# A change to a kernel

A Trainium2 kernel in Tile for eight cores. Each change is traced through the code before it is run; then its result is given, and at the end why.

## The inputs

From the reference program:

~~~python
kernel_name = 'mk_prb_d1_jaxref_r4_a3a1dd'
~~~

The reference program's inputs, by name, type and shape, before any split over the cores:

~~~text
L0_attn_x: bfloat16 [2, 2048, 256]
L0_attn_Wqk_t: bfloat16 [256, 256]
L0_attn_Wv_t: bfloat16 [256, 256]
L0_attn_Wo_t: bfloat16 [256, 256]
L0_attn_tau_t: bfloat16 [16, 1, 1]
L0_attn_Wqk_c: bfloat16 [256, 256]
L0_attn_Wv_c: bfloat16 [256, 256]
L0_attn_Wo_c: bfloat16 [256, 256]
L0_attn_tau_c: bfloat16 [8, 1, 1]
L0_attn_ln1_w: bfloat16 [256]
L0_attn_ln1_b: bfloat16 [256]
L0_attn_ln2_w: bfloat16 [256]
L0_attn_ln2_b: bfloat16 [256]
L0_attn_gamma1: bfloat16 [256]
L0_attn_gamma2: bfloat16 [256]
L0_ffn_router_W: bfloat16 [256, 8]
L0_ffn_router_b: bfloat16 [8]
L0_ffn_W1: bfloat16 [8, 256, 1024]
L0_ffn_b1: bfloat16 [8, 1024]
L0_ffn_W2: bfloat16 [8, 1024, 256]
L0_ffn_b2: bfloat16 [8, 256]
~~~

## The kernel

This version passes the check below.

~~~python
import concourse.bass as bass
import concourse.tile as tile
from concourse import mybir
from concourse.libnrt import logical_to_physical_core_id
from concourse.masks import make_identity
from concourse.kernels.custom_comms.operand import get_peer_info
dt = mybir.dt
BF, F32 = dt.bfloat16, dt.float32
A = mybir.AluOpType
AF = mybir.ActivationFunctionType
AX = mybir.AxisListType
EPS = 1e-5
ALL = [list(range(8))]
def input_shard_spec():
    head4 = ("core_b", "hbm")
    return {
        "L0_attn_Wqk_t": (None, head4),
        "L0_attn_Wv_t": (None, head4),
        "L0_attn_tau_t": (head4, None, None),
    }
def kernel(tc, ins, outs):
    nc = tc.nc
    V, S, G, PE, SY = nc.vector, nc.scalar, nc.gpsimd, nc.tensor, nc.sync
    out = outs[0]
    x = ins["L0_attn_x"]
    from contextlib import ExitStack
    es = ExitStack()
    with es:
        cst = es.enter_context(tc.sbuf_pool(name="cst", bufs=1))
        wk = es.enter_context(tc.sbuf_pool(name="wk", bufs=2))
        ep = es.enter_context(tc.sbuf_pool(name="ep", bufs=7))
        wpl = es.enter_context(tc.sbuf_pool(name="wpl", bufs=6))
        dr = es.enter_context(tc.tile_pool(name="dram", bufs=1, space=bass.MemoryType.DRAM))
        sp_ = es.enter_context(tc.psum_pool(name="sps", bufs=3))
        op_ = es.enter_context(tc.psum_pool(name="ops", bufs=1))
        mp_ = es.enter_context(tc.psum_pool(name="mps", bufs=1))
        def ct(shape, dtype, name):
            return cst.tile(shape, dtype, name=name)
        wide = [True]
        def misc():
            if wide[0]:
                return sp_.tile([128, 1024], F32, name="sm", tag="s")[:, 0:512]
            return mp_.tile([128, 512], F32, name="misc", tag="misc")[:]
        def miscb():
            if wide[0]:
                return sp_.tile([128, 2048], BF, name="smb", tag="s")[:, 0:1024]
            return mp_.tile([128, 1024], BF, name="miscb", tag="misc")[:]
        es.enter_context(tc.manual_schedule(engines={mybir.EngineType.PE, mybir.EngineType.Activation}))
        S.preload_act_table_set("natural_log_exp_and_others")
        idf = ct([128, 128], F32, "idf")
        make_identity(nc, idf[:])
        idb = ct([128, 128], BF, "idb")
        V.tensor_copy(idb[:], idf[:])
        warm = ct([128, 512], BF, "warm")
        V.memset(warm[:], 0.0)
        pid = SY.partition_id()
        bsel = pid // 4
        wq = ct([128, 2, 64], BF, "wq")
        S.dma_start(out=wq[:], in_=ins["L0_attn_Wqk_t"].rearrange("(k p) c -> p k c", p=128))
        wv = ct([128, 2, 64], BF, "wv")
        S.dma_start(out=wv[:], in_=ins["L0_attn_Wv_t"].rearrange("(k p) c -> p k c", p=128))
        vec8 = ct([8, 128], BF, "vec8")
        for i, n in enumerate(("ln1_w", "ln1_b", "ln2_w", "ln2_b")):
            S.dma_start(out=vec8[2 * i:2 * i + 2], in_=ins["L0_attn_" + n].rearrange("(k p) -> k p", p=128))
        tau4 = ct([128, 4], BF, "tau4")
        S.dma_start(out=tau4[:], in_=ins["L0_attn_tau_t"].rearrange("h a b -> (a b) h").broadcast_to([128, 4]))
        xt = [ct([128, 4, 256], BF, f"xt{P}") for P in range(4)]
        xv = x.rearrange("b (q c2 P t) d -> b P c2 t q d", q=4, c2=2, P=4, t=64)
        for P in range(4):
            for c2 in range(2):
                SY.dma_start(out=xt[P][64 * c2:64 * c2 + 64], in_=xv[bass.ds(bsel, 1), P, c2][0])
        xo = ct([128, 4, 256], BF, "xo")
        xv2 = x.rearrange("b (c P t) d -> b c t P d", c=8, P=4, t=64)
        for b in range(2):
            SY.dma_start(out=xo[64 * b:64 * b + 64], in_=xv2[b, bass.ds(pid, 1)][0])
        rw = ct([128, 2, 8], BF, "rw")
        SY.dma_start(out=rw[:], in_=ins["L0_ffn_router_W"].rearrange("(k p) c -> p k c", p=128))
        rb = ct([128, 8], BF, "rb")
        SY.dma_start(out=rb[:], in_=ins["L0_ffn_router_b"].rearrange("(o c) -> o c", o=1).broadcast_to([128, 8]))
        b1r = ct([64, 128], BF, "b1r")
        SY.dma_start(out=b1r[:], in_=ins["L0_ffn_b1"].rearrange("e (f p) -> (e f) p", p=128))
        b2 = ct([8, 256], BF, "b2")
        SY.dma_start(out=b2[:], in_=ins["L0_ffn_b2"][:, :])
        wqc = ct([128, 2, 256], BF, "wqc")
        SY.dma_start(out=wqc[:], in_=ins["L0_attn_Wqk_c"].rearrange("(k p) c -> p k c", p=128))
        wvc = ct([128, 2, 256], BF, "wvc")
        SY.dma_start(out=wvc[:], in_=ins["L0_attn_Wv_c"].rearrange("(k p) c -> p k c", p=128))
        woc = ct([128, 2, 256], BF, "woc")
        SY.dma_start(out=woc[:], in_=ins["L0_attn_Wo_c"].rearrange("(k p) c -> p k c", p=128))
        gam1 = ct([128, 256], BF, "gam1")
        SY.dma_start(out=gam1[:], in_=ins["L0_attn_gamma1"].rearrange("(o c) -> o c", o=1).broadcast_to([128, 256]))
        gam2 = ct([128, 256], BF, "gam2")
        SY.dma_start(out=gam2[:], in_=ins["L0_attn_gamma2"].rearrange("(o c) -> o c", o=1).broadcast_to([128, 256]))
        tauc = ct([128, 2], BF, "tauc")
        tcv = ins["L0_attn_tau_c"].rearrange("(v k) a b -> k (a b) v", k=4)
        for k in range(4):
            SY.dma_start(out=tauc[32 * k:32 * k + 32], in_=tcv[k].broadcast_to([32, 2]), allow_slow_non_contiguous=True)
        wo = ct([128, 4, 256], BF, "wo")
        V.memset(wo[:], 0.0)
        wov = ins["L0_attn_Wo_t"].rearrange("(R h d) c -> h d R c", h=4, d=16)
        for h in range(4):
            SY.dma_start(out=wo[32 * h:32 * h + 16], in_=wov[h])
        wps = misc()
        for _ in range(24):
            PE.matmul(wps, lhsT=warm[:, 0:128], rhs=warm[:], start=True, stop=True)
        def rsq(out_ap, in_ap):
            t = wk.tile([128, 4], F32, name="rsqt")
            n = in_ap.shape[1]
            S.activation(t[:, 0:n], in_ap, AF.Ln)
            S.activation(out_ap, t[:, 0:n], AF.Exp, scale=-0.5)
        pv = miscb()
        PE.transpose(pv[:, 0:8], vec8[:], idb[0:8, 0:8])
        lnv = ct([128, 8], F32, "lnv")
        V.tensor_copy(lnv[:], pv[:, 0:8])
        def lnc(i, k):
            return lnv[:, 2 * i + k:2 * i + k + 1]
        lb1 = ct([128, 2, 128], BF, "lb1")
        lb2 = ct([128, 2, 128], BF, "lb2")
        for k in range(2):
            V.tensor_copy(lb1[:, k, :], lnc(1, k).broadcast_to([128, 128]))
            V.tensor_copy(lb2[:, k, :], lnc(3, k).broadcast_to([128, 128]))
        pb = misc()
        for k in range(2):
            PE.matmul(pb[:, 0:64], lhsT=lb1[:, k, :], rhs=wv[:, k, :], start=(k == 0), stop=(k == 1))
        vb = ct([128, 64], F32, "vb")
        V.tensor_copy(vb[:], pb[:, 0:64])
        LT, RT, VA, LR = [], [], [], []
        for P in range(4):
            LR.append(ct([128, 1024], BF, f"LR{P}"))
            LT.append(LR[P][:, 0:512])
            RT.append(LR[P][:, 512:1024])
            VA.append(ct([128, 4, 4, 32], BF, f"VA{P}"))
            G.memset(VA[P][:, :, :, 16:32], 1.0)
        Lx = [ct([128, 4, 4, 32], BF, f"Lx{i}") for i in range(2)]
        Rx = [ct([128, 4, 4, 32], BF, f"Rx{i}") for i in range(2)]
        for i in range(2):
            G.memset(Lx[i][:, :, :, 16:32], 0.0)
            G.memset(Rx[i][:, :, :, 16:32], 0.0)
            G.memset(Lx[i][:, :, :, 19:22], 1.0)
            G.memset(Rx[i][:, :, :, 16:19], 1.0)
        wp = ct([128, 2, 128], BF, "wp")
        def build_wp():
            stau = ct([128, 4], F32, "stau")
            V.tensor_scalar(stau[:], tau4[:], 1e-18, 0.5, op0=A.max, op1=A.mult)
            S.activation(stau[:], stau[:], AF.Ln)
            S.activation(stau[:], stau[:], AF.Exp, scale=0.5)
            for k in range(2):
                V.scalar_tensor_tensor(
                    wp[:, k, 0:64].rearrange("p (h d) -> p h d", d=16),
                    wq[:, k, :].rearrange("p (h d) -> p h d", d=16), lnc(0, k),
                    stau[:].unsqueeze(2).broadcast_to([128, 4, 16]), op0=A.mult, op1=A.mult)
                V.tensor_scalar(wp[:, k, 64:128], wv[:, k, :], lnc(0, k), None, op0=A.mult)
        def prep(P):
            st = wk.tile([128, 4, 6], F32, name="st")
            mv = wk.tile([128, 4, 2], F32, name="mv")
            for q in range(4):
                V.bn_stats(st[:, q, :], xt[P][:, q, :])
                V.bn_aggr(mv[:, q, :], st[:, q, :])
            sc = wk.tile([128, 4], F32, name="sc")
            V.tensor_scalar(sc[:], mv[:, :, 1], 1.0 + EPS, EPS * EPS + EPS, op0=A.mult, op1=A.add)
            yield -1
            rsq(sc[:], sc[:])
            nm = wk.tile([128, 4], F32, name="nm")
            V.scalar_tensor_tensor(nm[:], mv[:, :, 0], -1.0, sc[:], op0=A.mult, op1=A.mult)
            z = wk.tile([128, 4, 256], BF, name="z")
            for q in range(4):
                (V if P == 0 and q < 3 else G).tensor_scalar(z[:, q, :], xt[P][:, q, :], sc[:, q:q + 1], nm[:, q:q + 1],
                                                  op0=A.mult, op1=A.add)
            yield -1
            pz = miscb()
            for q in range(4):
                for k in range(2):
                    PE.transpose(pz[:, k * 512 + q * 128:k * 512 + q * 128 + 128], z[:, q, k * 128:k * 128 + 128], idb[:])
            zT = wk.tile([128, 2, 512], BF, name="zT")
            V.tensor_copy(zT[:].rearrange("p k t -> p (k t)"), pz)
            yield 1
            pr = misc()
            for q in range(4):
                for k in range(2):
                    PE.matmul(pr[:, q * 128:q * 128 + 128], lhsT=zT[:, k, q * 128:q * 128 + 128], rhs=wp[:, k, :],
                              start=(k == 0), stop=(k == 1))
            prv = pr.rearrange("p (q c h d) -> p q c h d", q=4, c=2, h=4)
            L, R = Lx[P % 2], Rx[P % 2]
            V.tensor_copy(L[:, :, :, 0:16], prv[:, :, 0])
            sq = wk.tile([128, 16, 16], F32, name="sq")
            Lv = L[:].rearrange("p q h d -> p (q h) d")
            Rv = R[:].rearrange("p q h d -> p (q h) d")
            G.tensor_copy(Rv[:, :, 0:16], Lv[:, :, 0:16])
            V.tensor_tensor(sq[:], Lv[:, :, 0:16], Lv[:, :, 0:16], op=A.mult)
            q2 = wk.tile([128, 16], F32, name="q2")
            V.tensor_reduce(q2[:], sq[:], axis=AX.X, op=A.add)
            V.tensor_scalar(Lv[:, :, 16], q2[:], -0.5, None, op0=A.mult)
            r1 = wk.tile([128, 16], F32, name="r1")
            V.scalar_tensor_tensor(r1[:], q2[:], -0.5, Lv[:, :, 16], op0=A.mult, op1=A.subtract)
            V.tensor_copy(Lv[:, :, 17], r1[:])
            V.tensor_tensor(Lv[:, :, 18], r1[:], Lv[:, :, 17], op=A.subtract)
            V.tensor_copy(Rv[:, :, 19:22], Lv[:, :, 16:19])
            V.tensor_tensor(VA[P][:, :, :, 0:16], prv[:, :, 1],
                            vb[:].rearrange("p (h d) -> p h d", h=4).unsqueeze(1).broadcast_to([128, 4, 4, 16]), op=A.add)
            yield 2
            pl = miscb()
            for q in range(4):
                PE.transpose(pl[:, q * 128:q * 128 + 128], L[:, q].rearrange("p h d -> p (h d)"), idb[:])
            for q in range(4):
                PE.transpose(pl[:, 512 + q * 128:512 + q * 128 + 128], R[:, q].rearrange("p h d -> p (h d)"), idb[:])
            V.tensor_copy(LR[P][:], pl)
        qcb = ct([128, 256], F32, "qcb")
        vcb = ct([128, 2], F32, "vcb")
        wqc2 = ct([128, 2, 256], BF, "wqc2")
        wvc2 = ct([128, 2, 256], BF, "wvc2")
        ones = ct([128, 128], F32, "ones")
        i32 = ct([128, 32], F32, "i32")
        tcs = ct([128, 4], F32, "tcs")
        def tailw():
            for R4 in range(4):
                V.tensor_mul(wo[:, R4, :], wo[:, R4, :], gam1[:])
            pb2 = misc()
            for k in range(2):
                PE.matmul(pb2[:, 0:256], lhsT=lb2[:, k, :], rhs=wqc[:, k, :], start=(k == 0), stop=(k == 1))
            V.tensor_copy(qcb[:], pb2[:, 0:256])
            yield 1
            pb3 = misc()
            for m in range(2):
                for k in range(2):
                    PE.matmul(pb3[:, m:m + 1], lhsT=wvc[:, k, m * 128:m * 128 + 128], rhs=lb2[:, k, 0:1],
                              start=(k == 0), stop=(k == 1))
            V.tensor_copy(vcb[:], pb3[:, 0:2])
            for k in range(2):
                V.tensor_scalar(wqc2[:, k, :], wqc[:, k, :], lnc(2, k), None, op0=A.mult)
                V.tensor_scalar(wvc2[:, k, :], wvc[:, k, :], lnc(2, k), None, op0=A.mult)
                V.tensor_mul(woc[:, k, :], woc[:, k, :], gam2[:])
            yield 1
            for b in range(2):
                V.tensor_scalar(tcs[:, 2 * b:2 * b + 2], tauc[:], 2048.0 ** -0.5, None, op0=A.mult)
            V.tensor_copy(i32[0:32, :], idf[0:32, 0:32])
            for k in range(1, 4):
                V.tensor_copy(i32[32 * k:32 * k + 32, :], idf[32 * k:32 * k + 32, 32 * k:32 * k + 32])
            V.memset(ones[:], 0.0)
            for k in range(4):
                V.memset(ones[32 * k:32 * k + 32, 32 * k:32 * k + 32], 1.0)
        NB, NO, SL = 16, 7, 64
        W1, W2 = ins["L0_ffn_W1"], ins["L0_ffn_W2"]
        xn = ct([128, 4, 256], F32, "xn")
        xnb = ct([128, 4, 256], BF, "xnb")
        xnT = ct([128, 2, 512], F32, "xnT")
        base = ct([128, 4, 256], F32, "base")
        gate = ct([128, 4], F32, "gate")
        posi = ct([128, 4], dt.int32, "posi")
        b1T = ct([128, NB, 8], F32, "b1T")
        exi = ct([128, NO], dt.int32, "exi")
        XD = dr.tile([NB * SL, 256], BF, name="XD")
        YD = dr.tile([NB * SL, 256], BF, name="YD")
        zer = ct([128, 256], BF, "zer")
        G.memset(zer[:], 0.0)
        XDv = XD[:].rearrange("(n p) d -> p n d", p=128)
        YDv = YD[:].rearrange("(n p) d -> n p d", p=128)
        zero_dma = SY.dma_start(out=XDv, in_=zer[:].unsqueeze(1).broadcast_to([128, NB // 2, 256])).ins
        xg = ct([128, NB // 2, 256], BF, "xg")
        xgT = ct([128, NB // 2, 2, 128], BF, "xgT")
        i8 = ct([128, 8], F32, "i8")
        rk = ct([128, 8], F32, "rk")
        triu = ct([128, 128], BF, "triu")
        oneb = ct([128, 128], BF, "oneb")
        rwf = ct([128, 2, 8], F32, "rwf")
        G.iota(i8[:], pattern=[[1, 8]], base=0, channel_multiplier=0, allow_small_or_imprecise_dtypes=True)
        G.iota(rk[:], pattern=[[-1, 8]], base=8, channel_multiplier=0, allow_small_or_imprecise_dtypes=True)
        G.memset(oneb[:], 1.0)
        G.affine_select(out=triu[:], in_=oneb[:], pattern=[[1, 128]], compare_op=A.is_gt, fill=0.0, base=0, channel_multiplier=-1)
        wtiles = {}
        def wload(n):
            w1 = wpl.tile([128, 2, 1024], BF, name="w1", tag="w1")
            w2 = wpl.tile([128, 8, 256], BF, name="w2", tag="w2")
            if n < 8:
                SY.dma_start(out=w1[:], in_=W1[n].rearrange("(k p) f -> p k f", p=128))
                SY.dma_start(out=w2[:], in_=W2[n].rearrange("(f p) c -> p f c", p=128))
            else:
                r = SY.value_load(exi[0:1, n - 8:n - 7], min_val=0, max_val=7)
                SY.dma_start(out=w1[:], in_=W1.rearrange("e (k p) f -> e p k f", p=128)[bass.ds(r, 1)][0])
                SY.dma_start(out=w2[:], in_=W2.rearrange("e (f p) c -> e p f c", p=128)[bass.ds(r, 1)][0])
            wtiles[n] = (w1, w2)
        def b3(ap):
            return ap.unsqueeze(2).broadcast_to([128, 4, 8])
        def b4(ap):
            return ap.unsqueeze(1).broadcast_to([128, 4, 8])
        gd = ct([128, 4, 8], F32, "gd")
        sel = ct([128, NO, 8], F32, "sel")
        def router():
            st = wk.tile([128, 4, 6], F32, name="st")
            mv = wk.tile([128, 4, 2], F32, name="mv")
            for q in range(4):
                V.bn_stats(st[:, q, :], xo[:, q, :])
                V.bn_aggr(mv[:, q, :], st[:, q, :])
            so = ct([128, 4], F32, "so")
            V.tensor_scalar(so[:], mv[:, :, 1], EPS, None, op0=A.add)
            V.tensor_copy(rwf[:], rw[:])
            yield -1
            rsq(so[:], so[:])
            nmo = ct([128, 4], F32, "nmo")
            V.scalar_tensor_tensor(nmo[:], mv[:, :, 0], -1.0, so[:], op0=A.mult, op1=A.mult)
            for q in range(4):
                V.tensor_scalar(xn[:, q, :], xo[:, q, :], so[:, q:q + 1], nmo[:, q:q + 1], op0=A.mult, op1=A.add)
            for q in range(4):
                G.tensor_copy(xnb[:, q, :], xn[:, q, :])
            yield -1
            for k in range(2):
                pt = misc()
                for q in range(4):
                    PE.transpose(pt[:, q * 128:q * 128 + 128], xn[:, q, k * 128:k * 128 + 128], idf[:])
                V.tensor_copy(xnT[:, k, :], pt)
                yield 1
            lg = ct([128, 4, 8], F32, "lg")
            for q0_ in (0, 2):
                plg = misc()
                for q in (q0_, q0_ + 1):
                    for k in range(2):
                        PE.matmul(plg[:, q * 8:q * 8 + 8], lhsT=xnT[:, k, q * 128:q * 128 + 128], rhs=rwf[:, k, :],
                                  start=(k == 0), stop=(k == 1))
                V.tensor_tensor(lg[:, q0_:q0_ + 2, :], plg[:, q0_ * 8:q0_ * 8 + 16].rearrange("p (q e) -> p q e", e=8),
                                rb[:].unsqueeze(1).broadcast_to([128, 2, 8]), op=A.add)
                if q0_ == 0:
                    yield 1
            mx = ct([128, 4], F32, "mx")
            V.tensor_reduce(mx[:], lg[:], axis=AX.X, op=A.max)
            V.tensor_tensor(lg[:], lg[:], b3(mx[:]), op=A.subtract)
            sc8 = ct([128, 4, 8], F32, "sc8")
            V.scalar_tensor_tensor(sc8[:], lg[:], 0.0, b4(rk[:]), op0=A.is_ge, op1=A.mult)
            V.tensor_reduce(mx[:], sc8[:], axis=AX.X, op=A.max)
            oh = ct([128, 4, 8], F32, "oh")
            V.tensor_tensor(oh[:], sc8[:], b3(mx[:]), op=A.is_equal)
            ohb = ct([128, 4, 8], BF, "ohb")
            V.tensor_copy(ohb[:], oh[:])
            yield 2
            eg = ct([128, 4, 8], F32, "eg")
            S.activation(eg[:], lg[:], AF.Exp)
            gs = ct([128, 4], F32, "gs")
            V.tensor_reduce(gs[:], eg[:], axis=AX.X, op=A.add)
            V.reciprocal(gate[:], gs[:])
            V.tensor_tensor(gd[:], oh[:], b3(gate[:]), op=A.mult)
            pc = misc()
            for q in range(4):
                for q1_ in range(q + 1):
                    PE.matmul(pc[:, q * 8:q * 8 + 8], lhsT=(triu if q1_ == q else oneb)[:], rhs=ohb[:, q1_, :],
                              start=(q1_ == 0), stop=(q1_ == q))
            for q in range(4):
                PE.matmul(pc[:, 32:40], lhsT=oneb[:], rhs=ohb[:, q, :], start=(q == 0), stop=(q == 3))
            cm = ct([128, 5, 8], F32, "cm")
            V.tensor_copy(cm[:].rearrange("p a e -> p (a e)"), pc[:, 0:40])
            cnt = cm[:, 4, :]
            cum = [ct([128, 16], F32, f"cum{i}") for i in range(4)]
            for i in range(4):
                G.memset(cum[i][:, 0:8], 0.0)
            ext = cum[0][:, 8:16]
            V.tensor_scalar(ext, cnt, float(SL), None, op0=A.is_gt)
            for i in range(2, 8):
                V.scalar_tensor_tensor(ext, cnt, float(SL * i), ext, op0=A.is_gt, op1=A.add)
            for i, sh in enumerate((1, 2, 4)):
                V.tensor_tensor(cum[i + 1][:, 8:16], cum[i][:, 8:16], cum[i][:, 8 - sh:16 - sh], op=A.add)
            ob = cum[3][:, 7:16]
            exf = ct([128, NO], F32, "exf")
            t8 = ct([128, NO, 8], F32, "t8")
            V.tensor_tensor(t8[:], ob[:, 1:9].unsqueeze(1).broadcast_to([128, NO, 8]),
                            i8[:, 0:NO].unsqueeze(2).broadcast_to([128, NO, 8]), op=A.is_le)
            V.tensor_reduce(exf[:], t8[:], axis=AX.X, op=A.add)
            V.tensor_scalar(exf[:], exf[:], 7.0, None, op0=A.min)
            V.tensor_copy(exi[:], exf[:])
            V.tensor_tensor(sel[:], i8[:].unsqueeze(1).broadcast_to([128, NO, 8]),
                            exf[:].unsqueeze(2).broadcast_to([128, NO, 8]), op=A.is_equal)
            t4 = ct([128, 4, 8], F32, "t4")
            pk = ct([128, 4, 4], F32, "pk")
            V.tensor_tensor(t4[:], cm[:, 0:4, :], oh[:], op=A.mult)
            V.tensor_reduce(pk[:, 0, :], t4[:], axis=AX.X, op=A.add)
            V.tensor_tensor(t4[:], b4(ob[:, 0:8]), oh[:], op=A.mult)
            V.tensor_reduce(pk[:, 1, :], t4[:], axis=AX.X, op=A.add)
            V.tensor_tensor(t4[:], b4(i8[:]), oh[:], op=A.mult)
            V.tensor_reduce(pk[:, 2, :], t4[:], axis=AX.X, op=A.add)
            f1 = ct([128, 4], F32, "f1")
            V.tensor_scalar(f1[:], pk[:, 0, :], float(SL), None, op0=A.is_ge)
            g0 = ct([128, 4], F32, "g0")
            V.tensor_copy(g0[:], f1[:])
            for i in range(2, 8):
                V.scalar_tensor_tensor(f1[:], pk[:, 0, :], float(SL * i), f1[:], op0=A.is_ge, op1=A.add)
            bl = ct([128, 4], F32, "bl")
            V.scalar_tensor_tensor(bl[:], f1[:], 7.0, pk[:, 1, :], op0=A.add, op1=A.add)
            V.tensor_tensor(bl[:], bl[:], pk[:, 2, :], op=A.subtract)
            V.tensor_tensor(bl[:], bl[:], g0[:], op=A.mult)
            V.tensor_tensor(bl[:], bl[:], pk[:, 2, :], op=A.add)
            V.tensor_tensor(bl[:], bl[:], f1[:], op=A.subtract)
            V.scalar_tensor_tensor(bl[:], bl[:], float(SL), pk[:, 0, :], op0=A.mult, op1=A.add)
            V.tensor_copy(posi[:], bl[:])
            sync = mybir.DependencyInfo(mybir.DependencyClass.Sync, mybir.DependencyReason.DATA)
            sc_ = []
            for q in range(4):
                si = G.indirect_dma_start(out=XD[:], out_offset=bass.IndirectOffsetOnAxis(ap=posi[:, q:q + 1], axis=0),
                                          in_=xnb[:, q, :], in_offset=None).ins
                for o in sc_:
                    tc.declare_no_dep(si, o, reason="different rows")
                tc.add_manual_dep(si, zero_dma.name, sync, reason="rows are cleared first")
                sc_.append(si)
            rb_ = SY.dma_start(out=xg[:], in_=XDv).ins
            for si in sc_:
                tc.add_manual_dep(rb_, si.name, sync, reason="all rows are in place")
            for k in range(NO):
                wload(8 + k)
        def router_b():
            pb1 = miscb()
            PE.transpose(pb1[:, 0:64], b1r[:], idb[0:64, 0:64])
            V.tensor_copy(b1T[:, 0:8, :].rearrange("p e f -> p (e f)"), pb1[:, 0:64])
            tb = ct([128, 8, 8], F32, "tb")
            for k in range(NO):
                V.tensor_tensor(tb[:], b1T[:, 0:8, :].rearrange("p e f -> p f e"),
                                sel[:, k:k + 1, :].broadcast_to([128, 8, 8]), op=A.mult)
                V.tensor_reduce(b1T[:, 8 + k, :], tb[:], axis=AX.X, op=A.add)
            yield 1
            pgt = misc()
            for q in range(4):
                PE.transpose(pgt[0:8, q * 128:q * 128 + 128], gd[:, q, :], idf[:])
            gT = ct([8, 512], BF, "gT")
            V.tensor_copy(gT[:], pgt[0:8, :])
            yield 1
            for q2_ in range(2):
                pbb = misc()
                for i in range(2):
                    q = 2 * q2_ + i
                    PE.matmul(pbb[:, i * 256:i * 256 + 256], lhsT=gT[:, q * 128:q * 128 + 128], rhs=b2[:], start=True, stop=True)
                V.tensor_tensor(base[:, 2 * q2_:2 * q2_ + 2, :].rearrange("p q d -> p (q d)"), pbb,
                                xo[:, 2 * q2_:2 * q2_ + 2, :].rearrange("p q d -> p (q d)"), op=A.add)
                yield 1
        def moe():
            yield -6
            for n0 in (0, 4):
                px = miscb()
                for n in range(4):
                    for k in range(2):
                        PE.transpose(px[:, (2 * n + k) * 128:(2 * n + k) * 128 + 128],
                                     xg[:, n0 + n, k * 128:k * 128 + 128], idb[:])
                V.tensor_copy(xgT[:, n0:n0 + 4].rearrange("p n k t -> p (n k t)"), px)
                yield 1
            hTs = {}
            def up(n):
                w1, w2 = wtiles[n]
                hTs[n] = wk.tile([128, 8, SL], BF, name="hT", tag="hT", bufs=8)
                ph = misc()
                for f in range(8):
                    for k in range(2):
                        PE.matmul(ph[:, f * SL:f * SL + SL], lhsT=w1[:, k, f * 128:f * 128 + 128],
                                  rhs=xgT[:, n // 2, k, (n % 2) * SL:(n % 2) * SL + SL], start=(k == 0), stop=(k == 1))
                hb = wk.tile([128, 8, SL], BF, name="hb")
                V.tensor_tensor(hb[:], ph.rearrange("p (f t) -> p f t", f=8),
                                b1T[:, n, :].unsqueeze(2).broadcast_to([128, 8, SL]), op=A.add)
                V.tensor_scalar(hTs[n][:], hb[:], 0.0, None, op0=A.max)
            def down(ps):
                py = misc()
                ys = wk.tile([128, 2, 256], BF, name="ys")
                for i, p in enumerate(ps):
                    ns = [n for n in (2 * p, 2 * p + 1) if n < 8 + NO]
                    for f in range(8):
                        for n in ns:
                            j = n % 2
                            PE.matmul(py[SL * j:SL * j + SL, 256 * i:256 * i + 256], lhsT=hTs[n][:, f, :],
                                      rhs=wtiles[n][1][:, f, :], start=(f == 0), stop=(f == 7), tile_position=(0, SL * j))
                    if i + 1 < len(ps):
                        half[0] = True
                        yield 0
                        half[0] = False
                full = 2 * ps[-1] + 1 < 8 + NO
                if full:
                    V.tensor_copy(ys[:].rearrange("p n d -> p (n d)"), py)
                    SY.dma_start(out=YDv[ps[0]:ps[0] + 2].rearrange("n p d -> p n d"), in_=ys[:])
                else:
                    V.tensor_copy(ys[:, 0, :], py[:, 0:256])
                    V.tensor_copy(ys[0:SL, 1, :], py[0:SL, 256:512])
                    SY.dma_start(out=YDv[ps[0]], in_=ys[:, 0, :])
                    SY.dma_start(out=YDv[ps[1]][0:SL], in_=ys[0:SL, 1, :])
            for n in range(8 + NO):
                up(n)
                yield 1
                if n % 4 == 0 and n > 0:
                    yield from down([n // 2 - 2, n // 2 - 1])
                    yield 1
            yield from down([6, 7])
            yield 1
            for q in range(4):
                G.indirect_dma_start(out=yg[:, q, :], out_offset=None, in_=YD[:],
                                     in_offset=bass.IndirectOffsetOnAxis(ap=posi[:, q:q + 1], axis=0))
        yg = ct([128, 4, 256], BF, "yg")
        fr = [ct([128, 8, 256], BF, f"fr{P}") for P in range(4)]
        for P in range(4):
            G.memset(fr[P][:], 0.0)
        vT = ct([128, 2, 512], BF, "vT")
        gacc = ct([128, 128], F32, "gacc")
        V.memset(gacc[:], 0.0)
        q0 = ct([128, 256], BF, "q0")
        q1 = ct([128, 256], BF, "q1")
        G.memset(q0[:], 0.0)
        G.memset(q1[:], 0.0)
        TPAIRS = []
        TS = {pr_: ct([128, 4, 4, 4, 128], BF, "TS%d%d" % pr_) for pr_ in TPAIRS}
        Scur, Ecur, Ocur = {}, {}, {}
        steps = [(P, J) for P in range(4) for J in range(16) if (J // 4, P) not in TPAIRS]
        def emit_S(k, keep_warm=0):
            P, J = steps[k]
            JP, Jq = J // 4, J % 4
            s = [sp_.tile([128, 1024], F32, name="s", tag="s") for _ in range(2)]
            for _ in range(keep_warm):
                PE.matmul(s[0][:, 0:512], lhsT=warm[:, 0:128], rhs=warm[:], start=True, stop=True)
            for h in (2, 0, 3, 1):
                PE.matmul(s[h // 2][:, (h % 2) * 512:(h % 2) * 512 + 512],
                          lhsT=LT[JP][32 * h:32 * h + 32, Jq * 128:Jq * 128 + 128],
                          rhs=RT[P][32 * h:32 * h + 32, :], start=True, stop=True, tile_position=(32 * h, 0))
            Scur[k] = s
        def emit_exp(k):
            e = [ep.tile([128, 1024], BF, name="e", tag="e") for _ in range(2)]
            for i in range(2):
                S.activation(e[i][:], Scur[k][i][:], AF.Exp)
            Ecur[k] = e
        def emit_AV(k):
            P, J = steps[k]
            JP, Jq = J // 4, J % 4
            first = k == 0 or steps[k - 1][0] != P
            last = k == len(steps) - 1 or steps[k + 1][0] != P
            if first:
                Ocur[P] = op_.tile([128, 512], F32, name="O", tag="O")
            O = Ocur[P]
            src = [(Pi, b) for Pi in range(P) if (Pi, P) in TPAIRS for b in range(4)] if first else []
            for h in range(4):
                PE.matmul(O[32 * h:32 * h + 32, :], lhsT=VA[JP][:, Jq, h, :],
                          rhs=Ecur[k][h // 2][:, (h % 2) * 512:(h % 2) * 512 + 512],
                          start=first, stop=last and not src, tile_position=(0, 32 * h))
            stored[P].extend(src)
            m = len(stored[P]) if last else min(len(stored[P]), 1)
            for i in range(m):
                Pi, b = stored[P].pop(0)
                for h in range(4):
                    PE.matmul(O[32 * h:32 * h + 32, :], lhsT=VA[Pi][:, b, h, :],
                              rhs=TS[(Pi, P)][:, b, h].rearrange("p q j -> p (q j)"),
                              start=False, stop=last and i == m - 1, tile_position=(0, 32 * h))
        stored = {P: [] for P in range(4)}
        def emit_T(k, half):
            P, J = steps[k]
            JP, Jq = J // 4, J % 4
            tp = miscb()
            for h in range(2):
                for b in range(4):
                    PE.transpose(tp[:, (4 * h + b) * 128:(4 * h + b) * 128 + 128],
                                 Ecur[k][half][:, h * 512 + b * 128:h * 512 + b * 128 + 128], idb[:])
            for h in range(2):
                V.tensor_copy(TS[(P, JP)][:, :, 2 * half + h, Jq, :],
                              tp[:, 512 * h:512 * h + 512].rearrange("p (b j) -> p b j", b=4))
        def finish(P, rcs):
            osb = Ocur[P]
            if P < 3:
                osb = wk.tile([128, 512], F32, name="osb")
                V.tensor_copy(osb[:], Ocur[P][:])
            den = wk.tile([128, 512], F32, name="den")
            V.stream_shuffle(den[:], osb[:], [16 + i % 16 for i in range(32)])
            yield -3
            S.activation(den[:], den[:], AF.Ln)
            S.activation(den[:], den[:], AF.Exp, scale=-1.0)
            snd = ct([128, 512], BF, f"snd{P}")
            V.tensor_tensor(snd[:], osb[:], den[:], op=A.mult)
            rc = ct([128, 8, 64], BF, f"rc{P}")
            with tc.collective(replica_groups=ALL, shared_outs=[rc[:]], sems=1) as cc:
                (sem,) = cc.sems
                cc.remote_dma_broadcast_einops(rc[:], snd[:], remote_sem=sem, rearrange="R p (S t) -> S p R t")
                cc.wait_inc(sem, 16, acquire=[rc[:]])
            yield -5
            px = misc()
            for r in range(4):
                for b in range(2):
                    PE.matmul(px[64 * b:64 * b + 64, 0:256], lhsT=rc[:, 4 * b + r, :], rhs=wo[:, r, :],
                              start=(r == 0), stop=(r == 3), tile_position=(0, 64 * b))
            x1 = wk.tile([128, 256], F32, name="x1")
            x1s[P] = x1
            V.tensor_tensor(x1[:], px[:, 0:256], xn[:, P, :], op=A.add)
            st = wk.tile([128, 6], F32, name="st2")
            mv = wk.tile([128, 2], F32, name="mv2")
            V.bn_stats(st[:], x1[:])
            V.bn_aggr(mv[:], st[:])
            sc = wk.tile([128, 1], F32, name="sc2")
            V.tensor_scalar(sc[:], mv[:, 1:2], EPS, None, op0=A.add)
            yield 2
            rsq(sc[:], sc[:])
            z2 = wk.tile([128, 256], BF, name="z2")
            V.tensor_scalar(z2[:], x1[:], mv[:, 0:1], sc[:], op0=A.subtract, op1=A.mult)
            if P < 3:
                V.tensor_tensor(base[:, P, :], base[:, P, :], x1[:], op=A.add)
            yield -1
            pt = miscb()
            for k in range(2):
                PE.transpose(pt[:, k * 128:k * 128 + 128], z2[:, k * 128:k * 128 + 128], idb[:])
            z2T = wk.tile([128, 2, 128], BF, name="z2T")
            V.tensor_copy(z2T[:].rearrange("p k t -> p (k t)"), pt[:, 0:256])
            yield 1
            pq = misc()
            for k in range(2):
                PE.matmul(pq[:, 0:256], lhsT=z2T[:, k, :], rhs=wqc2[:, k, :], start=(k == 0), stop=(k == 1))
            qf = wk.tile([128, 256], BF, name="qf")
            V.tensor_tensor(qf[:], pq[:, 0:256], qcb[:], op=A.add)
            V.tensor_copy(q0[0:64, :], qf[0:64, :])
            V.tensor_copy(q1[64:128, :], qf[64:128, :])
            yield 1
            pg = misc()
            for b, qb in enumerate((q0, q1)):
                for m in range(2):
                    for k in range(4):
                        c0 = m * 128 + 32 * k
                        o0 = b * 64 + m * 32
                        PE.matmul(pg[32 * k:32 * k + 32, o0:o0 + 32], lhsT=qb[:, c0:c0 + 32], rhs=qf[:, c0:c0 + 32],
                                  start=True, stop=True, tile_position=(0, 32 * k))
            gi = V.tensor_tensor(gacc[:], gacc[:], pg[:, 0:128], op=A.add)
            last_gram.append(gi.ins)
            yield 1
            pvv = misc()
            for m in range(2):
                for k in range(2):
                    PE.matmul(pvv[:, m * 128:m * 128 + 128], lhsT=wvc2[:, k, m * 128:m * 128 + 128], rhs=z2T[:, k, :],
                              start=(k == 0), stop=(k == 1))
            for m in range(2):
                V.tensor_scalar(vT[:, m, P * 128:P * 128 + 128], pvv[:, m * 128:m * 128 + 128], vcb[:, m:m + 1], None, op0=A.add)
        last_gram, x1s, half = [], {}, [False]
        lanes = []
        def add(prio, g, ready, isprep=False):
            lanes.append([prio, ready, g, isprep])
            lanes.sort(key=lambda t: t[0])
        def advance(k, force=False, only=None):
            for ln in list(lanes):
                if only is not None and ln[0] not in only:
                    continue
                if ln[1] <= k or (force and ln[3]):
                    try:
                        if ln[0] <= 5:
                            with tc.high_priority(offset=40):
                                d = next(ln[2])
                        else:
                            d = next(ln[2])
                        ln[1] = k + abs(d)
                        if d < 0:
                            continue
                    except StopIteration:
                        lanes.remove(ln)
                    return True
            return False
        p0, p1 = prep(0), prep(1)
        next(p0)
        next(p0)
        build_wp()
        next(p1)
        for _ in p0:
            next(p1)
        for n in range(8):
            wload(n)
        wide[0] = False
        add(1, p1, 0, True)
        add(2, prep(2), 0, True)
        add(3, prep(3), 2, True)
        add(5, router(), 4)
        add(6, tailw(), 14)
        moe_added = False
        emit_S(0)
        NS = len(steps)
        for k in range(NS):
            P, J = steps[k]
            emit_exp(k)
            if k + 1 < NS:
                need = max(steps[k + 1][0], steps[k + 1][1] // 4)
                while any(0 < l[0] <= need and l[3] for l in lanes):
                    advance(k, force=True)
                emit_S(k + 1)
            advance(k)
            emit_AV(k)
            if half[0]:
                advance(k, only=(7,))
            if not moe_added and not any(l[0] == 5 for l in lanes) and k > 6:
                add(6, router_b(), k + 1)
                add(7, moe(), k)
                moe_added = True
            if k == NS - 1 or steps[k + 1][0] != P:
                add(-1, finish(P, None), k)
        wide[0] = True
        k = NS
        while lanes:
            advance(k, only=(7,) if half[0] else None)
            k += 1
        with tc.issue_after(last_gram[-1]):
            V.tensor_tensor(base[:, 3, :], base[:, 3, :], x1s[3][:], op=A.add)
            for q in range(4):
                V.scalar_tensor_tensor(base[:, q, :], yg[:, q, :], gate[:, q:q + 1], base[:, q, :], op0=A.mult, op1=A.add)
        gr = ct([128, 8, 128], F32, "gr")
        with tc.collective(replica_groups=ALL, shared_outs=[gr[:]], sems=1) as cc:
            (sem,) = cc.sems
            cc.remote_dma_broadcast_einops(gr[:], gacc[:], remote_sem=sem, repeat="R p f -> S p R f")
            cc.wait_inc(sem, 16, acquire=[gr[:]])
        Gm = ct([128, 128], F32, "Gm")
        V.tensor_reduce(Gm[:], gr[:].rearrange("p r f -> p f r"), axis=AX.X, op=A.add)
        Gd = ct([128, 4, 32], F32, "Gd")
        G3 = Gm[:].rearrange("p (g d) -> p g d", d=32)
        V.tensor_tensor(Gd[:], G3, i32[:].unsqueeze(1).broadcast_to([128, 4, 32]), op=A.mult)
        pqd = misc()
        PE.matmul(pqd[:, 0:128], lhsT=ones[:], rhs=Gd[:].rearrange("p g d -> p (g d)"), start=True, stop=True)
        u = ct([128, 4, 32], F32, "u")
        V.scalar_tensor_tensor(u[:].rearrange("p g d -> p (g d)"), Gm[:], 2.0, pqd[:, 0:128], op0=A.mult, op1=A.subtract)
        V.tensor_tensor(u[:], u[:], tcs[:].unsqueeze(2).broadcast_to([128, 4, 32]), op=A.mult)
        um = ct([128, 4], F32, "um")
        V.tensor_reduce(um[:], u[:], axis=AX.X, op=A.max)
        V.tensor_tensor(u[:], u[:], um[:].unsqueeze(2).broadcast_to([128, 4, 32]), op=A.subtract)
        S.activation(u[:], u[:], AF.Exp)
        us = ct([128, 4], F32, "us")
        V.tensor_reduce(us[:], u[:], axis=AX.X, op=A.add)
        ur = ct([128, 4], F32, "ur")
        V.reciprocal(ur[:], us[:])
        ab = ct([128, 4, 32], BF, "ab")
        V.tensor_tensor(ab[:], u[:], ur[:].unsqueeze(2).broadcast_to([128, 4, 32]), op=A.mult)
        T = ct([128, 4, 256], BF, "T")
        for b in range(2):
            pT = misc()
            for m in range(2):
                for k in range(4):
                    sl = slice(32 * k, 32 * k + 32)
                    PE.matmul(pT[sl, m * 256:m * 256 + 256], lhsT=ab[sl, 2 * b + m, :], rhs=woc[sl, m, :],
                              start=True, stop=True, tile_position=(32 * k, 32 * k))
            if b:
                S.copy(T[:, 2 * b:2 * b + 2, :].rearrange("p m c -> p (m c)"), pT[:])
            else:
                V.tensor_copy(T[:, 2 * b:2 * b + 2, :].rearrange("p m c -> p (m c)"), pT[:])
        fin = ct([128, 4, 256], BF, "fin")
        for P in range(4):
            pf = misc()
            for m in range(2):
                for b in range(2):
                    c0 = P * 128 + 64 * b
                    PE.matmul(pf[64 * b:64 * b + 64, 0:256], lhsT=vT[:, m, c0:c0 + 64], rhs=T[:, 2 * b + m, :],
                              start=(m == 0), stop=(m == 1), tile_position=(0, 64 * b))
            V.tensor_tensor(fin[:, P, :], pf[:, 0:256], base[:, P, :], op=A.add)
        with tc.collective(replica_groups=ALL, shared_outs=[t[:] for t in fr], sems=4) as cc:
            for arm in tc.SwitchCoreId([mybir.EngineType.Pool]):
                rank = arm.logical % 8
                pas = [type(arm.pa).from_phys(logical_to_physical_core_id(arm.logical - rank + r, arm.node_id_4),
                                              node_id=arm.node_id_4) for r in range(8)]
                peer = get_peer_info(arm.pa, pas[0])
                for P in range(4):
                    cc.remote_dma(fr[P][:, rank, :], fin[:, P, :], remote_sem=cc.sems[P],
                                  pid=peer.peer_pid, routing_id=peer.peer_routing_id, dma_engine_mask=peer.peer_dma_mask)
                if rank == 0:
                    total = sum(bin(get_peer_info(pa, pas[0]).peer_dma_mask).count("1") for pa in pas)
                    for P in range(4):
                        cc.wait_inc(cc.sems[P], total, acquire=[fr[P][:]])
        ov = out.rearrange("b (c P t) d -> b P t c d", c=8, P=4, t=64)
        for P in range(4):
            for b in range(2):
                (SY if b else S).dma_start(out=ov[b, P], in_=fr[P][64 * b:64 * b + 64])
~~~

## The check

Each version is built for the chip and then run in the instruction-level simulator with its race detector on. The run must end, and the outputs must be finite and agree with the reference within bounds. A version can fail by a data race, a semaphore race, a deadlock, NaN or inf, wrong values, a read of memory that it has not written, or a refusal by the build. The simulator fills memory that was never written with NaN and refuses most reads of bytes that still belong to an earlier tile. Tile gives a tile its slot at its first write; tiles of one tag take their slots in the order in which the code first writes them, while other ready work may be reordered; a deadlock over slots is found when the kernel is built.

## Change 1, to the kernel above

~~~diff
--- before.py
+++ after.py
@@ -238,6 +238,9 @@
             V.memset(ones[:], 0.0)
             for k in range(4):
                 V.memset(ones[32 * k:32 * k + 32, 32 * k:32 * k + 32], 1.0)
+            for P in range(4):
+                yield 1
+                G.memset(fr[P][:], 0.0)
         NB, NO, SL = 16, 7, 64
         W1, W2 = ins["L0_ffn_W1"], ins["L0_ffn_W2"]
         xn = ct([128, 4, 256], F32, "xn")
@@ -484,8 +487,6 @@
                                      in_offset=bass.IndirectOffsetOnAxis(ap=posi[:, q:q + 1], axis=0))
         yg = ct([128, 4, 256], BF, "yg")
         fr = [ct([128, 8, 256], BF, f"fr{P}") for P in range(4)]
-        for P in range(4):
-            G.memset(fr[P][:], 0.0)
         vT = ct([128, 2, 512], BF, "vT")
         gacc = ct([128, 128], F32, "gacc")
         V.memset(gacc[:], 0.0)
~~~

### Trace

1. The diff in order.
 - Hunk 1: at the end of `tailw()`, four trips of `yield 1` then `G.memset(fr[P][:], 0.0)`. Touches `fr0..fr3` (SBUF, [128, 8, 256] bf16) and the lane turns of `tailw`.
 - Hunk 2: removes the same four memsets at kernel level, after `fr` is made. No tag, shape, bank or semaphore changes.

2. Name and legality. `fr` is bound at kernel level before `add(6, tailw(), 14)`, and the generator body runs only on `next`, so the closure finds it. GpSimd memset into SBUF is legal.

3. Are the zeros still before the arrivals and the output read? `while lanes:` drains every lane before the last `tc.collective(... shared_outs=[t[:] for t in fr] ...)`. The memsets are therefore still written in code ahead of that collective and ahead of `in_=fr[P][64 * b:64 * b + 64]`. This suspicion closes on the drain loop.

4. Do the four added turns move other lanes? `advance` returns True after one lane whose `d` is not negative, and continues past a negative `d`. Each added `yield 1` costs a turn. `router_b()` shares priority 6 but is added later, so the stable sort keeps it behind `tailw`. Its emission time needs a hand run.

5. Early trips. Before the loop, `p1` stands at its third yield.
 - k=0: p1 yields 2, ready 2. k=1: p2 stage 1, ready 2. k=2: p1 ends.
 - k=3: p2 and p3 yield -1, both ready 4. k=4, 5: p2 yields 1, then 2, ready 7.
 - k=6: p3 yields -1, ready 7; router stage 1 yields -1, ready 7.
 - k=7: need is 2, the forced call ends p2; then p3 yields 1. k=8: p3 yields 2, ready 10.
 - k=9: router yields -1, ready 10. k=10: p3 ends.
 - k=11, 12, 13: router yields 1 each time. k=14: router yields 2, ready 16.

6. Middle trips, same before and after the change.
 - k=15: `tailw` stage 1, ready 16; then `add(-1, finish(P, None), k)` for P=0.
 - k=16: finish 0 yields -3, ready 19; the router ends; `router_b` is added with ready 17 and `moe` with ready 16.
 - k=17: `tailw` stage 2, ready 18. k=18: `tailw` stage 3, through `ones`.

7. Before the change `tailw` ends at k=18. At k=19 finish 0 yields -5 (ready 24) and `router_b` writes `b1T`. k=20 writes `gT`, k=21 writes `base[:, 0:2]`, k=22 writes `base[:, 2:4]`. Finish 0 then takes k=24, and reads `base` at k=26, five turns after the write.

8. After the change k=18 stops at the first added yield, ready 19.
 - k=19: finish 0 yields -5, ready 24; `tailw` memsets `fr0`, ready 20.
 - k=20: `fr1`. k=21: `fr2`. k=22: `fr3`, then StopIteration.
 - k=23: `router_b` stage 1 (`b1T`), ready 24.
 - k=24: finish 0, priority -1, goes first: `x1` and its statistics, `yield 2`, ready 26, turn used.
 - k=25: `router_b` stage 2 (`gT`), ready 26.
 - k=26: finish 0 goes first again: `rsq`, `z2`, then `V.tensor_tensor(base[:, P, :], base[:, P, :], x1[:], op=A.add)` with P=0. It yields -1, so the same call goes on to `router_b` stage 3, the first write of `base[:, 0:2, :]`.

9. Does anything else write `base[:, 0, :]` earlier? The lines naming `base` are its `ct`, the `router_b` add, the finish add and the final adds after the drain. No memset covers it. So the add at k=26 reads `base[:, 0, :]` that nothing has written, and Tile's tracking follows the code order, so no wait can put the later write first.

10. What follows. The bytes read are the simulator's NaN fill. `router_b` then overwrites `base[:, 0:2, :]` from `pbb` and `xo`, so if the run went on, `x1` of P=0 would be missing from the residual: finite but wrong. The unwritten read comes first.

11. Remaining places. `moe` stays behind `router_b` and so still finds `b1T` written. `qcb`, `wqc2` and `vcb` are written in the unchanged turns 15 to 18, before finish 0 uses them.

12. Weighing. The zeros of `fr` are safely placed; the damage is the lane shift. It is set when the code is emitted, so it holds on every schedule. The forecast is a read of unwritten `base`, with NaN on the way as the nearest alternative label.

Verdict before the run: it reads memory that it has not written, or goes out of bounds (chance of passing: 4 in 100).

### Result

The version read memory that it had not written, or went out of bounds.

~~~text
concourse.bass_interp.WorkerFailure: Worker process crashed during simulation: 1 (exit code 1), 2 (exit code 1), 3 (exit code 1), 4 (exit code 1), 5 (exit code 1), 6 (exit code 1), 7 (exit code 1), 8 (exit code 1)
Worker 1 raised RuntimeError: Attempt to read data for sbuf tensor base_261 (id: 56) accessed memory that's uninitialized
(The other workers' errors are in this exception's `raised`, and on stderr.)
~~~

## Why change 1 failed

Another version passed the same check. Against the failing version:

~~~diff
--- before.py
+++ after.py
@@ -238,9 +238,6 @@
             V.memset(ones[:], 0.0)
             for k in range(4):
                 V.memset(ones[32 * k:32 * k + 32, 32 * k:32 * k + 32], 1.0)
-            for P in range(4):
-                yield 1
-                G.memset(fr[P][:], 0.0)
         NB, NO, SL = 16, 7, 64
         W1, W2 = ins["L0_ffn_W1"], ins["L0_ffn_W2"]
         xn = ct([128, 4, 256], F32, "xn")
@@ -475,6 +472,8 @@
                     SY.dma_start(out=YDv[ps[0]], in_=ys[:, 0, :])
                     SY.dma_start(out=YDv[ps[1]][0:SL], in_=ys[0:SL, 1, :])
             for n in range(8 + NO):
+                if n < 4:
+                    G.memset(fr[n][:], 0.0)
                 up(n)
                 yield 1
                 if n % 4 == 0 and n > 0:
~~~

The message names `base`, read before anything wrote it. Its only writers are the `V.tensor_tensor(base[:, 2 * q2_:2 * q2_ + 2, :]...` adds in `router_b()`, then the `finish` add and the final adds, which also read it. The four added `yield 1` turns keep `tailw`, at priority 6 and ahead of `router_b` in the stable sort, busy through k=22. `router_b` starts at k=23 instead of k=19. `finish(0)` wakes at k=24 with priority -1 and takes k=24 and k=26; `router_b` gets only k=25 in between. At k=26 `finish(0)` writes `V.tensor_tensor(base[:, P, :], base[:, P, :], x1[:], op=A.add)` first; its -1 then lets `router_b` write `base[:, 0:2, :]` in the same call. Tile takes dependencies from code order, so it orders the write after the read.

Deleting the loop of `yield 1` and `G.memset(fr[P][:], 0.0)` in `tailw` restores the write at k=21 and is the cure. The memsets in `moe` under `if n < 4:` replace the zeroing of `fr` without adding a turn.

A chip would be harmed too (not run): the later write replaces the sum, so `x1` of P=0 is lost from the residual. This follows from the code.

The trace in hindsight. Steps 8 and 9 decided it: the hand run puts the `finish(0)` read and the first write of `base[:, 0:2, :]` both at k=26, read first, and the message confirms the tensor. The turn counts recompute as printed, including step 7's five turns from k=21 to k=26 in the passing order. The result settles the doubt left open in step 12, whether the unwritten read or a NaN would be reported first. The lost `x1` of step 10 was never reached in the run; the passing version does not have it, since the write again comes before the add. No step rested on left-out lines.

To carry over. When a change adds yields to one lane of a priority-scheduled set of generators, replay the turns of the lanes behind it and check that each buffer they first write is still written, in code order, before a higher-priority lane reads it.
